# A change to a kernel

A Trainium2 kernel in raw Bass. Each change is traced through the code before it is run; then its result is given, and at the end why.

## The inputs

The reference program's inputs, by name, type and shape:

~~~text
L0_attn_x: float32 [4, 512, 128]
L0_attn_W_in: float32 [128, 512]
L0_attn_conv_w: float32 [256, 4]
L0_attn_conv_b: float32 [256]
L0_attn_W_x: float32 [256, 33]
L0_attn_dt_w: float32 [256]
L0_attn_dt_b: float32 [256]
L0_attn_A_log: float32 [256, 16]
L0_attn_D: float32 [256]
L0_attn_W_out: float32 [256, 128]
L0_ffn_Wp: float32 [128, 128]
L0_ffn_bp: float32 [128]
L0_ffn_We: float32 [8, 128, 128]
L0_ffn_be: float32 [8, 128]
L0_ffn_Vg: float32 [8, 128, 64]
L0_c: float32 [4, 128]
L0_wmod: float32 [128, 768]
~~~

## The kernel

This version passes the check below. Parts that the changes do not touch are left out, as marked.

~~~python
from contextlib import ExitStack
import numpy as np
import concourse.bass as bass
from concourse import mybir
ALU = mybir.AluOpType
ACT = mybir.ActivationFunctionType
AX = mybir.AxisListType.X
F32 = mybir.dt.float32
BF16 = mybir.dt.bfloat16
P = 128
NB = 4
T = 512
NT = T // P
DI = 256
NH = DI // P
NS = 16
KC = 4
NE = 8
RV = 64
NP3 = 3
NPART = NS * NP3 + NP3
C_AT = 64
EPS = 1e-5
SMALL = {"selE": NE, "conv_b": NH, "dt_w": NH, "dt_b": NH, "D": NH, "A_log": NH * NS, "conv_w": NH * KC, "low": 8, "sel": NS + 1, "tri": NE * NE}
EARLY = ["vec_ln1", "act_rstd1", "vec_xn1", "pe_xT", "act_hT"]
HEAD = EARLY + ["pe_x0", "pe_x1", "act_x0", "act_x1", "vec_c0", "act_t0", "vec_x0", "vec_c1", "act_t1", "vec_x1",
                "pe_ssm", "act_hi", "vec_u", "act_mid", "sp_c", "vec_parts", "pe_delta", "act_soft", "vec_soft",
                "soft_sum", "soft_add", "delta_x"]
LEAD = {"vec_ln1": -6, "act_rstd1": -5, "vec_xn1": -4, "pe_xT": -2, "act_hT": -2,
        "pe_x0": 0, "act_x0": 0, "vec_c0": 0.5, "pe_x1": 0.6, "act_x1": 0.6, "act_t0": 1, "vec_c1": 1, "pe_z0": 1,
        "vec_x0": 2, "act_t1": 2, "act_z0": 2, "vec_z0": 2, "vec_x1": 2, "pe_z1": 3, "act_z1": 3, "vec_z1": 3,
        "pe_ssm": 4, "act_hi": 4, "sp_c": 4, "vec_u": 5, "act_mid": 6, "vec_parts": 7, "pe_delta": 8, "act_soft": 8,
        "vec_soft": 9, "soft_sum": 9.5, "soft_add": 10, "delta_x": 11}
LAG = {"vec_y": 1, "pool_g": 2, "pe_wout": 5.4, "vec_x2": 5.6, "act_rstd2": 6.6, "vec_xn2": 7.4, "pe_xT2": 9, "act_h2T": 9,
       "pe_r0": 10, "act_r0": 10, "pe_r1": 11, "act_r1": 11, "pe_r2": 12, "act_r2": 12, "pe_r3": 13, "act_r3": 13,
       "vec_clamp": 14, "act_sqrt": 15, "vec_gate1": 16, "act_gexp": 17, "vec_gate2": 18, "pe_wT": 20, "act_wT": 20,
       "pe_o": 21}
for _e in range(NE):
    LAG |= {f"pe_b{_e}": 21 + _e, f"vec_h{_e}": 21 + _e}
    if _e >= 2:
        LAG[f"pe_a{_e - 2}"] = 21 + _e
LAG |= {f"pe_a{NE - 2}": 29, f"pe_a{NE - 1}": 30, "vec_out": 31, "pool_out": 31, "sp_out": 31}
FIT = [0.95, 0.75, 0.48]
SETUP = {"pe_z0": 0, "pe_z1": 0, "act_z0": 0, "vec_z0": 0, "act_z1": 0, "vec_z1": 0, "pe_gate0": 4, "pe_gate1": 4, "vec_gates": 5, "pool_wog": 6, "pe_V0": 8, "pe_V1": 8, "vec_V": 9}
def plan():
    steps = [[] for _ in range(NB * NS)]
    for name, n in SETUP.items():
        steps[n].append((name, 0))
    for q in range(NB - 1):
        fit = FIT[q]
        for name, n in LAG.items():
            steps[NS * (q + 1) + int(n * fit)].append((name, q))
    for q in range(1, NB):
        for name, n in LEAD.items():
            steps[max(NS * (q - 1) + int(n), 0)].append((name, q))
    order = [("modulate", 0)] + [(name, 0) for name in HEAD] + [("first", 0)]
    for s, pieces in enumerate(steps):
        order += [("scan", s), *pieces]
    return order + [("last", 0)] + [(name, NB - 1) for name in LAG]
C_AHEAD = 4
AHEAD = 3
BEHIND = 3
NG = 3
W9_AT = 32
def bank_plan(order, shared_banks):
    uses, turn = {}, []
    for name, q in order:
        if name in shared_banks:
            count, sem, per, first = shared_banks[name]
            for i in range(count):
                k = len(turn)
                before = turn[k - NG] if k >= NG else None
                uses.setdefault((name, q), []).append((k % NG, before))
                turn.append((sem, per * q + first + i))
    return uses
def adaln_mamba_experts(nc, x, W_in, smalls, W_x, W_out, We_Wp, be_bp, VgT, cT, wmod, eye, C_dram, out):
    order = plan()
    with ExitStack() as ctx:
        def sb(name, shape, dt=F32):
            return ctx.enter_context(nc.sbuf_tensor(name, shape, dt))
        def ps(name, shape):
            return ctx.enter_context(nc.psum_tensor(name, shape, F32))
        ND, NX, NHB, NPB, NC, NW = 4, 4, 4, 4, 5, 3
        def sem(name):
            return ctx.enter_context(nc.semaphore(name))
# ... lines 86 to 89 left out
        (c_in, wm_in, ident_in, small_in, win_in, wx_in, wo_in, v_in, w9_in, b9_in) = map(sem, (
            "c_in", "wm_in", "ident_in", "small_in", "win_in", "wx_in", "wo_in", "v_in", "w9_in",
            "b9_in"))
# ... lines 93 to 103 left out
            "xT_done", "hT_ready", "x_done", "z_done", "xin_ready", "tap_done", "conv_done",
            "xth_ready", "xconv_ready", "zth_ready", "zgate_ready"))
        (ssm_done, C_rows_ready, C_stored, hi_ready, rest_ready, mid_ready, parts_ready, delta_done,
         dabs_ready, softin_half, softin_ready, dexp_ready, dw1_ready, dcor_ready, dlog_ready,
         dsum_ready, delta_ready, dx_ready) = map(sem, (
            "ssm_done", "C_rows_ready", "C_stored", "hi_ready", "rest_ready", "mid_ready",
            "parts_ready", "delta_done", "dabs_ready", "softin_half", "softin_ready", "dexp_ready",
            "dw1_ready", "dcor_ready", "dlog_ready", "dsum_ready", "delta_ready", "dx_ready"))
        (Bps_ready, dA_half, dA_ready, dBx_ready, scan_done, prod_ready, nsum_done) = map(sem, (
            "Bps_ready", "dA_half", "dA_ready", "dBx_ready", "scan_done", "prod_ready",
            "nsum_done"))
        (y_ready, yg_ready, wout_done, x2_ready, xT2_done, h2T_ready) = map(sem, (
            "y_ready", "yg_ready", "wout_done", "x2_ready", "xT2_done", "h2T_ready"))
# ... lines 117 to 122 left out
            "gs_ready", "gr_ready", "rw_ready", "msk_ready", "keep_ready", "fw_ready", "sw_ready",
            "swz_ready", "rsw_ready", "w_ready", "w_hi_ready", "w_part0", "w_rest_ready",
            "w_mid_ready", "w_part1", "w_parts_ready", "wT_done", "wTp_ready", "wT_ready"))
        (o_start, b_done, wh_ready, a_done, acc_ready, out_ready, stored) = map(sem, (
            "o_start", "b_done", "wh_ready", "a_done", "acc_ready", "out_ready", "stored"))
        normT_done = [xT_done, xT2_done]
        shared_banks = {
            "pe_xT": (1, hT_ready, 1, 1), "pe_x0": (1, conv_done, 2, 1), "pe_x1": (1, conv_done, 2, 2),
            "pe_z0": (1, zgate_ready, 2, 1), "pe_z1": (1, zgate_ready, 2, 2), "pe_ssm": (1, rest_ready, 1, 1),
            "pe_delta": (1, softin_ready, 1, 1), "pe_wout": (1, x2_ready, 1, 1), "pe_xT2": (1, h2T_ready, 1, 1),
            "pe_wT": (1, wT_ready, 1, 1), **{f"pe_b{e}": (1, wh_ready, NE, e + 1) for e in range(NE)},
            "pe_gate0": (1, gates_read, 2, 1), "pe_gate1": (1, gates_read, 2, 2),
            "pe_V0": (1, M_ready, 2, 1), "pe_V1": (1, M_ready, 2, 2),
# ... lines 136 to 138 left out
        Win = sb("Win", [P, 2 * DI])
# ... lines 140 to 144 left out
        convb, dtw, dtb, Dsk = (part_of[k] for k in ("conv_b", "dt_w", "dt_b", "D"))
# ... lines 146 to 153 left out
        A = sb("A", [P, NH, NS])
        Wo = sb("Wo", [P, NH, P])
        Wog = sb("Wog", [P, NB, NH, P])
        W9 = sb("W9", [P, (NE + 1) * P])
        b9 = sb("b9", [W9_AT + NE + 1, P])
        V = sb("V", [RV, NE, P])
        M = sb("M", [P, NE, P])
        c_sb = sb("c_sb", [P, NB])
        c_th = sb("c_th", [P, NB])
# ... lines 163 to 166 left out
        mod1 = sb("mod1", [P, 4, NB])
# ... lines 168 to 174 left out
        lnv = sb("lnv", [P, 2, NT])
        rstd = sb("rstd", [P, 2, NT])
        xn = sb("xn", [P, 2, NT, P])
        hT = sb("hT", [P, T])
        h2T = sb("h2T", [P, NB, T])
        xch = sb("xch", [P, NH, T])
        th = sb("th", [P, NH, T])
        xconv = sb("xconv", [P, 2, NH, T])
# ... lines 183 to 186 left out
        dexp = sb("dexp", [P, NH, T])
        drel = sb("drel", [P, NH, T])
        dlog = sb("dlog", [P, NH, T])
        dw1 = sb("dw1", [P, NH, T])
        delta = sb("delta", [P, 2, NH, T])
        dx = sb("dx", [P, 2, NH, T])
# ... lines 193 to 225 left out
        wT9_all = sb("wT9_all", [P, T])
        wT9 = wT9_all[0:W9_AT + NE + 1, :]
        wh = sb("wh", [P, NW, T])
        graw = wT9_all
        acc = sb("acc", [P, NT, P])
        gsgn = acc[:, :, :].rearrange("p j o -> p (j o)")
        Bps = [ps(f"Bps{i}", [P, T]) for i in range(2)]
        Yps = ps("Yps", [P, NH, T])
        Ops = ps("Ops", [P, T])
        G = [ps(f"G{i}", [P, T]) for i in range(NG)]
# ... lines 236 to 248 left out
        def _(sp):
            for dst, src, landed in loads:
                sp.dma_start(dst, src).then_inc(landed, 16)
            def load_C(s):
                sp.wait_ge(C_stored, 16 * (s // NS + 1))
                if s >= NC:
                    sp.wait_ge(prod_ready, s - NC + 1)
                sp.dma_start(C_sb[:, s % NC], C_dram[s // NS, s % NS].partition_broadcast(P)
                             ).then_inc(C_in[s % NC], 16)
            for name, q in order:
                if name == "sp_c":
                    sp.wait_ge(C_rows_ready, q + 1)
                    sp.dma_start(C_dram[q], C_rows).then_inc(C_stored, 16)
                elif name == "first":
                    for s in range(C_AHEAD):
                        load_C(s)
                elif name == "scan":
                    if q + C_AHEAD <= last_s:
                        load_C(q + C_AHEAD)
                elif name == "sp_out":
                    sp.wait_ge(out_ready, q + 1)
                    sp.dma_start(out[q].rearrange("(j p) i -> p j i", p=P), x_sb[:, q]).then_inc(stored, 16)
            sp.wait_ge(stored, 16 * NB)
        def soft_sum(eng, q):
            eng.wait_ge(dcor_ready, q + 1)
            eng.wait_ge(dlog_ready, q + 1)
            eng.tensor_tensor(dlog[:, :, :], dlog[:, :, :], dw1[:, :, :], ALU.subtract).then_inc(dsum_ready, 1)
        def soft_add(eng, q):
            eng.wait_ge(dsum_ready, q + 1)
            eng.wait_ge(softin_ready, q + 1)
            if q >= 2:
                eng.wait_ge(dA_ready, NS * (q - 1))
            eng.tensor_tensor(delta[:, q % 2], dlog[:, :, :], drel[:, :, :], ALU.add).then_inc(delta_ready, 1)
        def delta_x(eng, q):
            eng.wait_ge(delta_ready, q + 1)
            eng.wait_ge(xconv_ready, 2 * (q + 1))
            if q >= 2:
                eng.wait_ge(dBx_ready, NS * (q - 1))
            eng.tensor_tensor(dx[:, q % 2], delta[:, q % 2], xconv[:, q % 2], ALU.mult).then_inc(dx_ready, 1)
        @block.gpsimd
        def _(pool):
            pool.memset(w41[:, :, :], 0.0).then_inc(w41_clear, 1)
            pool.wait_ge(w41_clear, 1)
            pool.memset(w41[:, :, W9_AT + NE:], 1.0).then_inc(w41_one, 1)
            for i in range(ND):
                pool.memset(dA[:, i, :, 0:1], 0.0).then_inc(reset_ready, 1)
            pool.wait_ge(small_in, 16)
            pool.tensor_copy(sel[:, :], selc).then_inc(sel_ready, 1)
            pool.tensor_copy(selE[:, :], part_of["selE"]).then_inc(sel_ready, 1)
            pool.wait_ge(wo_in, 16)
            pool.tensor_scalar(Wo[:, :, :], Wo[:, :, :], 0.5, 1.0, ALU.mult, ALU.mult).then_inc(Woh_ready, 1)
            for name, q in order:
                if name == "scan":
                    s = q
                    pool.wait_ge(scan_done, s + 1)
                    pool.wait_ge(C_in[s % NC], 16 * (s // NC + 1))
                    if s >= NPB:
                        pool.wait_ge(nsum_done, s - NPB + 1)
                    pool.tensor_tensor(prod[:, s % NPB], hs[:, s % NHB],
                                       C_sb[:, s % NC].unsqueeze(1).to_broadcast([P, NH, T]),
                                       ALU.mult).then_inc(prod_ready, 1)
                elif name == "pool_wog":
                    pool.wait_ge(gates_ready, 2)
                    pool.wait_ge(Woh_ready, 1)
                    for b in range(NB):
                        pool.tensor_tensor(Wog[:, b], Wo[:, :, :],
                                           gate[:, b, 0].unsqueeze(1).to_broadcast([P, NH, P]),
                                           ALU.mult).then_inc(Wog_ready, 1)
                elif name == "soft_sum" and q > 0:
                    soft_sum(pool, q)
                elif name == "soft_add" and q > 0:
                    soft_add(pool, q)
                elif name == "delta_x" and q > 0:
                    delta_x(pool, q)
                elif name == "pool_g":
                    pool.wait_ge(y_ready, 2 * (q + 1))
                    pool.wait_ge(zgate_ready, 2 * (q + 1))
                    if q > 0:
                        pool.wait_ge(wout_done, q)
                    pool.tensor_tensor(y2[:, :, :], y2[:, :, :], zz[:, q % 2], ALU.mult).then_inc(yg_ready, 1)
                elif name == "pool_out":
                    pool.wait_ge(acc_ready, q + 1)
                    pool.tensor_tensor(x_sb[:, q], acc[:, :, :], x_sb[:, q], ALU.add).then_inc(out_ready, 1)
        @block.scalar
        def _(act):
            act.preload_act_table_set("natural_log_exp_and_others")
            act.wait_ge(c_in, 16)
            act.activation(c_th[:, :], c_sb[:, :], ACT.Exp, scale=-1.0).then_inc(cth_ready, 1)
            act.wait_ge(small_in, 16)
            act.activation(convbh[:, :], convb[:, :], ACT.Copy, scale=0.5).then_inc(convbh_ready, 1)
            act.activation(Ae[:, :, :], Al[:, :, :], ACT.Exp).then_inc(Ae_ready, 1)
            def exps(s):
                q, n = divmod(s, NS)
                act.wait_ge(delta_ready, q + 1)
                act.wait_ge(A_ready, 1)
                act.wait_ge(reset_ready, ND)
                if s >= ND:
                    act.wait_ge(scan_done, s - ND + 1)
                for h in range(NH):
                    act.activation(dA[:, s % ND, h, 1:T], delta[:, q % 2, h, 1:T], ACT.Exp,
                                   scale=A[:, h, n:n + 1]).then_inc(dA_half if h == 0 else dA_ready, 1)
            def rstd_of(which, q):
                act.wait_ge(stats_ready[which], NT * (q + 1))
                if q > 0:
                    act.wait_ge(rstd_ready[which], q)
                act.activation(lnv[:, which], mv[:, which, :, 1], ACT.Ln, bias=low[:, 2:3]).then_inc(lnv_ready[which], 1)
                act.wait_ge(lnv_ready[which], q + 1)
                if q > 0:
                    act.wait_ge(xn_ready[which], NT * q)
                act.activation(rstd[:, which], lnv[:, which], ACT.Exp, scale=-0.5).then_inc(rstd_ready[which], 1)
            for name, q in order:
                g = banks.get(("pe_" + name[4:], q)) if name.startswith("act_") else None
# ... lines 361 to 366 left out
                elif name == "modulate":
                    act.wait_ge(mod_done, 1)
                    act.copy(mod[:, :, :], Yps[:, 0, 0:16].rearrange("p (k b) -> p k b", k=4)).then_inc(mod_ready, 1)
                    act.activation(mod1[:, :, :], Yps[:, 0, 0:16].rearrange("p (k b) -> p k b", k=4), ACT.Identity,
                                   bias=1.0).then_inc(mod_ready, 1)
                elif name == "act_rstd1":
                    rstd_of(0, q)
                elif name == "act_rstd2":
                    rstd_of(1, q)
                elif name == "act_hT":
                    g = banks[("pe_xT", q)]
                    act.wait_ge(xT_done, q + 1)
                    act.wait_ge(mod_ready, 2)
                    if q > 0:
                        act.wait_ge(x_done, 2 * q)
                        act.wait_ge(z_done, 2 * q)
                    act.activation(hT[:, :], G[g[0][0]][:, :], ACT.Identity, scale=mod1[:, 1, q:q + 1],
                                   bias=mod[:, 0, q:q + 1]).then_inc(hT_ready, 1)
                elif name == "act_h2T":
                    g = banks[("pe_xT2", q)]
                    act.wait_ge(xT2_done, q + 1)
                    act.activation(h2T[:, q], G[g[0][0]][:, :], ACT.Identity, scale=mod1[:, 3, q:q + 1],
                                   bias=mod[:, 2, q:q + 1]).then_inc(h2T_ready, 1)
                elif name in ("act_x0", "act_x1"):
                    h = int(name[-1])
                    k = 2 * q + h
                    act.wait_ge(x_done, k + 1)
                    act.wait_ge(taps_ready, 1)
                    act.wait_ge(convbh_ready, 1)
# ... lines 396 to 424 left out
                elif name == "act_mid":
                    act.wait_ge(rest_ready, q + 1)
                    if q > 0:
                        act.wait_ge(parts_ready, q)
                    act.copy(mid[0:NPART, :], rest).then_inc(mid_ready, 1)
                elif name == "act_soft":
                    g = G[banks[("pe_delta", q)][0][0]]
                    act.wait_ge(delta_done, q + 1)
                    if q > 0:
                        act.wait_ge(dcor_ready, q)
                    for h in range(NH):
                        act.activation(dexp[:, h], g[:, :], ACT.Abs, scale=dtw[:, h:h + 1],
                                       bias=dtb[:, h:h + 1]).then_inc(dabs_ready, 1)
                    if q > 0:
                        act.wait_ge(delta_ready, q)
                    for h in range(NH):
                        act.activation(drel[:, h], g[:, :], ACT.Relu, scale=dtw[:, h:h + 1], bias=dtb[:, h:h + 1]
                                       ).then_inc(softin_half if h == 0 else softin_ready, 1)
                    act.wait_ge(dabs_ready, 2 * (q + 1))
                    act.activation(dexp[:, :, :], dexp[:, :, :], ACT.Exp, scale=-1.0).then_inc(dexp_ready, 1)
                    act.wait_ge(dexp_ready, q + 1)
                    if q > 0:
                        act.wait_ge(delta_ready, q)
                    act.activation(dlog[:, :, :], dexp[:, :, :], ACT.Ln, bias=1.0).then_inc(dlog_ready, 1)
                elif name[:5] == "act_r":
                    j = int(name[-1])
                    for i in range(2):
# ... lines 452 to 455 left out
                        for e in range(4):
                            act.activation(G[g[i][0]][:, e * P:(e + 1) * P], G[g[i][0]][:, e * P:(e + 1) * P], ACT.Square,
                                           accum_out=r2[:, q, j, 4 * i + e:4 * i + e + 1]
                                           ).then_inc(sq_some if e < 3 else sq_done, 1)
                elif name == "act_sqrt":
                    act.wait_ge(clamp_ready, q + 1)
# ... lines 462 to 468 left out
                elif name == "act_gexp":
                    act.wait_ge(gd_ready, q + 1)
                    if q > 0:
                        act.wait_ge(rw_ready, q)
                    act.activation(ge[:, :, :], gd[:, :, :], ACT.Exp).then_inc(ge_ready, 1)
                elif name == "act_wT":
                    g = G[g[0][0]]
                    act.wait_ge(wT_done, q + 1)
                    if q > 0:
                        act.wait_ge(b_done, NE * q)
                        act.wait_ge(o_start, q)
                    act.copy(wTp[:, :], g[0:NP3 * NE, :]).then_inc(wTp_ready, 1)
                    act.copy(wT9[W9_AT:, :], g[W9_AT:W9_AT + NE + 1, :]).then_inc(wT_ready, 1)
        @block.vector
        def _(vec):
            vec.wait_ge(c_in, 16)
            vec.wait_ge(cth_ready, 1)
            vec.tensor_scalar(c_h[:, :], c_th[:, :], 1.0, None, ALU.add).then_inc(ch_ready, 1)
            vec.wait_ge(ch_ready, 1)
            vec.reciprocal(c_th[:, :], c_h[:, :]).then_inc(csig_ready, 1)
            vec.wait_ge(csig_ready, 1)
            vec.tensor_tensor(c_s[:, :], c_th[:, :], c_sb[:, :], ALU.mult).then_inc(cs_ready, 1)
            vec.wait_ge(small_in, 16)
            vec.tensor_scalar(taps[:, :, :], conv_w, 0.5, None, ALU.mult).then_inc(taps_ready, 1)
            vec.wait_ge(Ae_ready, 1)
            vec.tensor_scalar(A[:, :, :], Ae[:, :, :], -1.0, None, ALU.mult).then_inc(A_ready, 1)
            def dbx(s):
                q = s // NS
                vec.wait_ge(Bps_ready, s + 1)
                vec.wait_ge(dx_ready, q + 1)
                if s >= NX:
                    vec.wait_ge(scan_done, s - NX + 1)
                vec.tensor_tensor(dBx[:, s % NX], dx[:, q % 2], Bps[s % 2][:, :].unsqueeze(1).to_broadcast([P, NH, T]),
                                  ALU.mult).then_inc(dBx_ready, 1)
            def stats_of(which, q, src):
                if q > 0:
                    vec.wait_ge(bn_ready[which], NT * q)
                    vec.wait_ge(stats_ready[which], NT * q)
                for j in range(NT):
                    vec.bn_stats(stats[:, which, j], src[:, q, j]).then_inc(bn_ready[which], 1)
                if q > 0:
                    vec.wait_ge(rstd_ready[which], q)
                    vec.wait_ge(xn_ready[which], NT * q)
                for j in range(NT):
                    vec.wait_ge(bn_ready[which], NT * q + j + 1)
                    vec.bn_aggr(mv[:, which, j], stats[:, which, j]).then_inc(stats_ready[which], 1)
            def norm_of(which, q, src):
                vec.wait_ge(rstd_ready[which], q + 1)
                vec.wait_ge(stats_ready[which], NT * (q + 1))
                if q > 0:
                    vec.wait_ge(normT_done[which], q)
                for j in range(NT):
                    vec.tensor_scalar(xn[:, which, j], src[:, q, j], mv[:, which, j, 0:1], rstd[:, which, j:j + 1],
                                      ALU.subtract, ALU.mult).then_inc(xn_ready[which], 1)
            for name, q in order:
# ... lines 524 to 545 left out
                elif name in ("vec_c0", "vec_c1"):
# ... lines 547 to 550 left out
                    for i in range(1, KC):
                        if k > 0 or i > 1:
                            vec.wait_ge(tap_done, 2 * k + i - 1)
                        vec.scalar_tensor_tensor(xch[:, h, i:], g[:, :T - i], taps[:, h, KC - 1 - i:KC - i],
                                                 xch[:, h, i:], ALU.mult, ALU.add
                                                 ).then_inc(tap_done if i < KC - 1 else conv_done, 1)
                elif name in ("vec_x0", "vec_x1"):
                    h = int(name[-1])
                    k = 2 * q + h
                    vec.wait_ge(xth_ready, k + 1)
                    if q >= 2:
                        vec.wait_ge(y_ready, 2 * (q - 1))
                        vec.wait_ge(dx_ready, q - 1)
                    vec.scalar_tensor_tensor(xconv[:, q % 2, h], th[:, h], 1.0, xch[:, h], ALU.add,
                                             ALU.mult).then_inc(xconv_ready, 1)
                elif name in ("vec_z0", "vec_z1"):
                    h = int(name[-1])
# ... lines 568 to 574 left out
                elif name == "vec_u":
                    g = banks[("pe_ssm", q)]
                    vec.wait_ge(hi_ready, q + 1)
                    if q > 0:
                        vec.wait_ge(mid_ready, q)
                        vec.wait_ge(parts_ready, q)
                    vec.scalar_tensor_tensor(rest, hi[0:NPART, :], low[0:NPART, 0:1],
                                             G[g[0][0]][0:NPART, :], ALU.mult, ALU.add).then_inc(rest_ready, 1)
                elif name == "vec_parts":
                    vec.wait_ge(mid_ready, q + 1)
                    if q >= 2:
                        vec.wait_ge(Bps_ready, NS * (q - 1))
                        vec.wait_ge(delta_done, q - 1)
                    vec.scalar_tensor_tensor(parts[0:NPART, q % 2], mid[0:NPART, :], low[0:NPART, 1:2],
                                             rest, ALU.mult, ALU.add).then_inc(parts_ready, 1)
                elif name == "vec_soft":
                    vec.wait_ge(dexp_ready, q + 1)
                    if q > 0:
                        vec.wait_ge(dsum_ready, q)
                    vec.tensor_scalar(dw1[:, :, :], dexp[:, :, :], 1.0, None, ALU.add).then_inc(dw1_ready, 1)
                    vec.wait_ge(dw1_ready, q + 1)
                    vec.scalar_tensor_tensor(dw1[:, :, :].rearrange("p h t -> p (h t)"),
                                             dw1[:, :, :].rearrange("p h t -> p (h t)"), -1.0,
                                             dexp[:, :, :].rearrange("p h t -> p (h t)"), ALU.add, ALU.subtract
                                             ).then_inc(dcor_ready, 1)
                elif name == "soft_sum" and q == 0:
                    soft_sum(vec, q)
                elif name == "soft_add" and q == 0:
                    soft_add(vec, q)
                elif name == "delta_x" and q == 0:
                    delta_x(vec, q)
                elif name == "vec_gates":
                    for i in range(2):
                        b = banks[(f"pe_gate{i}", 0)][0][0]
# ... lines 609 to 612 left out
                        vec.wait_ge(gates_read, i + 1)
                        vec.tensor_scalar(gsgn, graw[:, :], 0.0, 2.0, ALU.is_ge, ALU.mult).then_inc(gsgn_twice, 1)
                        vec.wait_ge(gsgn_twice, i + 1)
                        vec.tensor_scalar(gsgn, gsgn, -1.0, None, ALU.add).then_inc(gsgn_ready, 1)
# ... lines 617 to 737 left out
        def _(pe):
            def shared(name, q, i=0):
                bank, before = banks[(name, q)][i]
                if before is not None:
                    pe.wait_ge(*before)
                return G[bank]
            def bcast_B(s):
                q, n = divmod(s, NS)
                pe.wait_ge(parts_ready, q + 1)
                pe.wait_ge(sel_ready, 2)
                if s >= 2:
                    pe.wait_ge(dBx_ready, s - 1)
                pe.matmul(Bps[s % 2][:, :], sel[0:NPART, n:n + 1].to_broadcast([NPART, P]), parts[0:NPART, q % 2], start=True, stop=True
                          ).then_inc(Bps_ready, 1)
            def nsum(s):
                q, n = divmod(s, NS)
                pe.wait_ge(prod_ready, s + 1)
                if n == 0:
                    pe.wait_ge(mod_ready, 2)
                    if q > 0:
                        pe.wait_ge(y_ready, 2 * q)
                for h in range(NH):
                    mm = pe.matmul(Yps[:, h], ident[:, :], prod[:, s % NPB, h], start=(n == 0), stop=(n == NS - 1))
                mm.then_inc(nsum_done, 1)
# ... lines 762 to 767 left out
            for name, q in order:
# ... lines 769 to 785 left out
                elif name == "pe_xT2":
                    g = shared(name, q)
                    pe.wait_ge(xn_ready[1], NT * (q + 1))
                    for j in range(NT):
                        mm = pe.transpose(g[:, j * P:(j + 1) * P], xn[:, 1, j], ident[:, :])
                    mm.then_inc(xT2_done, 1)
                elif name in ("pe_x0", "pe_x1"):
                    h = int(name[-1])
                    g = shared(name, q)
                    pe.wait_ge(hT_ready, q + 1)
                    pe.wait_ge(win_in, 16)
                    pe.matmul(g[:, :], Win[:, h * P:(h + 1) * P], hT[:, :], start=True, stop=True).then_inc(x_done, 1)
                elif name in ("pe_z0", "pe_z1"):
                    h = int(name[-1])
                    g = shared(name, q)
                    pe.matmul(g[:, :], Win[:, DI + h * P:DI + (h + 1) * P], hT[:, :], start=True, stop=True
                              ).then_inc(z_done, 1)
                elif name == "pe_ssm":
                    g = shared(name, q)
                    pe.wait_ge(wx_in, 16)
                    pe.wait_ge(xconv_ready, 2 * (q + 1))
                    for h in range(NH):
                        mm = pe.matmul(g[0:C_AT + NS, :], Wx[:, h], xconv[:, q % 2, h], start=(h == 0), stop=(h == NH - 1))
                    mm.then_inc(ssm_done, 1)
                elif name == "pe_delta":
                    g = shared(name, q)
# ... lines 812 to 848 left out
                elif name == "pe_wT":
# ... lines 850 to 853 left out
                    for j in range(NT):
                        mm = pe.transpose(g[0:W9_AT + NE + 1, j * P:(j + 1) * P], w41[:, j], ident[:, :])
                    mm.then_inc(wT_done, 1)
                elif name == "pe_o":
                    pe.wait_ge(w9_in, 16)
                    pe.wait_ge(b9_in, 16)
                    pe.wait_ge(wT_ready, q + 1)
                    pe.wait_ge(h2T_ready, q + 1)
                    if q > 0:
                        pe.wait_ge(acc_ready, q)
                    for j in range(NT):
                        pe.matmul(Ops[:, j * P:(j + 1) * P], h2T[:, q, j * P:(j + 1) * P], W9[:, NE * P:],
                                  start=(j == 0), stop=False, skip_group_check=True)
                        mm = pe.matmul(Ops[:, j * P:(j + 1) * P], wT9[W9_AT:, j * P:(j + 1) * P], b9[W9_AT:, :],
                                       start=False, stop=False, skip_group_check=True)
                    mm.then_inc(o_start, 1)
                elif name[:4] == "pe_b":
                    e = int(name[-1])
                    g = shared(name, q)
                    pe.wait_ge(wTp_ready, q + 1)
                    pe.matmul(g[:, :], selE[0:NP3 * NE, e:e + 1].to_broadcast([NP3 * NE, P]), wTp[:, :], start=True,
                              stop=True).then_inc(b_done, 1)
                elif name[:4] == "pe_a":
                    e = int(name[-1])
                    pe.wait_ge(wh_ready, NE * q + e + 1)
                    for j in range(NT):
                        mm = pe.matmul(Ops[:, j * P:(j + 1) * P], wh[:, (NE * q + e) % NW, j * P:(j + 1) * P], W9[:, e * P:(e + 1) * P],
                                       start=False, stop=(e == NE - 1), skip_group_check=True)
                    mm.then_inc(a_done, 1)
def kernel(L0_attn_x, L0_attn_W_in, L0_attn_conv_w, L0_attn_conv_b, L0_attn_W_x, L0_attn_dt_w, L0_attn_dt_b,
# ... lines 884 to 886 left out
    def halves(a):
        return a.reshape(NH, P).T
# ... lines 889 to 926 left out
    for name, a in arrays.items():
        a = np.ascontiguousarray(a)
        ins["in_" + name] = a
        args.append(nc.dram_tensor("in_" + name, a.shape, mybir.dt.from_np(a.dtype), kind="ExternalInput").ap())
    out = nc.dram_tensor("out", (NB, T, P), F32, kind="ExternalOutput").ap()
    C_dram = nc.dram_tensor("C_dram", (NB, NS, T), F32, kind="Internal").ap()
# ... lines 933 to 935 left out
~~~

## The check

Each version is built for the chip and then run in the instruction-level simulator with its race detector on. The run must end, and the outputs must be finite and agree with the reference within bounds. A version can fail by a data race, a semaphore race, a deadlock, NaN or inf, wrong values, a read of memory that it has not written, or a refusal by the build. The simulator fills memory that was never written with NaN and refuses most reads of bytes that still belong to an earlier tile. The race detector takes semaphore waits and drains, with what follows from them, as order. Queue order serves between TensorE's matmuls and transposes, except in the row-tile case below; on another engine it does not order a compute instruction's write after an earlier compute instruction's read, whatever the distance. It also counts as data races, when nothing orders them, two engines on one PSUM bank and 32-partition quadrant, reads included; two matmuls from different row tiles of one tiling mode into one bank and quadrant; and two Pool instructions in which different Q7 cores both read or both write the same 16 partitions, the cores being counted from each operand's start partition. A wait on an engine's compute instruction covers its earlier compute instructions. Most reads of SBUF or PSUM bytes last written under another tensor's name are refused, padding included.

## Change 1, to the kernel above

~~~diff
--- before.py
+++ after.py
@@ -23,25 +23,31 @@
 EPS = 1e-5
 SMALL = {"selE": NE, "conv_b": NH, "dt_w": NH, "dt_b": NH, "D": NH, "A_log": NH * NS, "conv_w": NH * KC, "low": 8, "sel": NS + 1, "tri": NE * NE}
 EARLY = ["vec_ln1", "act_rstd1", "vec_xn1", "pe_xT", "act_hT"]
-HEAD = EARLY + ["pe_x0", "pe_x1", "act_x0", "act_x1", "vec_c0", "act_t0", "vec_x0", "vec_c1", "act_t1", "vec_x1",
-                "pe_ssm", "act_hi", "vec_u", "act_mid", "sp_c", "vec_parts", "pe_delta", "act_soft", "vec_soft",
-                "soft_sum", "soft_add", "delta_x"]
+HEAD = [(name, 0) for name in EARLY] + [("vec_ln1", 1), ("pe_x0", 0), ("pe_x1", 0), ("act_rstd1", 1), ("vec_xn1", 1)] + [
+    (name, 0) for name in (
+        "act_x0", "vec_c0", "act_x1", "act_t0", "vec_x0", "vec_c1", "act_t1", "vec_x1",
+        "pe_z0", "pe_ssm", "pe_z1", "act_z0", "vec_z0", "act_z1", "vec_z1", "act_hi", "vec_u", "act_mid", "sp_c")] + [
+    ("pe_xT", 1), ("act_hT", 1)] + [
+    (name, 0) for name in (
+        "vec_parts", "pe_delta", "act_soft0", "act_soft1", "vec_soft0", "soft_sum0", "soft_add0", "delta_x0",
+        "vec_soft1", "soft_sum1", "soft_add1", "delta_x1")] + [("first", 0)]
 LEAD = {"vec_ln1": -6, "act_rstd1": -5, "vec_xn1": -4, "pe_xT": -2, "act_hT": -2,
         "pe_x0": 0, "act_x0": 0, "vec_c0": 0.5, "pe_x1": 0.6, "act_x1": 0.6, "act_t0": 1, "vec_c1": 1, "pe_z0": 1,
         "vec_x0": 2, "act_t1": 2, "act_z0": 2, "vec_z0": 2, "vec_x1": 2, "pe_z1": 3, "act_z1": 3, "vec_z1": 3,
-        "pe_ssm": 4, "act_hi": 4, "sp_c": 4, "vec_u": 5, "act_mid": 6, "vec_parts": 7, "pe_delta": 8, "act_soft": 8,
-        "vec_soft": 9, "soft_sum": 9.5, "soft_add": 10, "delta_x": 11}
+        "pe_ssm": 4, "act_hi": 4, "sp_c": 4, "vec_u": 5, "act_mid": 6, "vec_parts": 7, "pe_delta": 8, "act_soft0": 8,
+        "act_soft1": 8, "vec_soft0": 9, "vec_soft1": 9, "soft_sum0": 9.5, "soft_add0": 9.5, "soft_sum1": 10,
+        "soft_add1": 10, "delta_x0": 11, "delta_x1": 11}
 LAG = {"vec_y": 1, "pool_g": 2, "pe_wout": 5.4, "vec_x2": 5.6, "act_rstd2": 6.6, "vec_xn2": 7.4, "pe_xT2": 9, "act_h2T": 9,
        "pe_r0": 10, "act_r0": 10, "pe_r1": 11, "act_r1": 11, "pe_r2": 12, "act_r2": 12, "pe_r3": 13, "act_r3": 13,
-       "vec_clamp": 14, "act_sqrt": 15, "vec_gate1": 16, "act_gexp": 17, "vec_gate2": 18, "pe_wT": 20, "act_wT": 20,
-       "pe_o": 21}
+       "pe_o": 14, "vec_clamp": 14, "act_sqrt": 15, "vec_gate1": 16, "act_gexp": 17, "vec_gate2": 18, "pe_wT": 20,
+       "act_wT": 20, "pe_bias": 21}
 for _e in range(NE):
     LAG |= {f"pe_b{_e}": 21 + _e, f"vec_h{_e}": 21 + _e}
     if _e >= 2:
         LAG[f"pe_a{_e - 2}"] = 21 + _e
 LAG |= {f"pe_a{NE - 2}": 29, f"pe_a{NE - 1}": 30, "vec_out": 31, "pool_out": 31, "sp_out": 31}
 FIT = [0.95, 0.75, 0.48]
-SETUP = {"pe_z0": 0, "pe_z1": 0, "act_z0": 0, "vec_z0": 0, "act_z1": 0, "vec_z1": 0, "pe_gate0": 4, "pe_gate1": 4, "vec_gates": 5, "pool_wog": 6, "pe_V0": 8, "pe_V1": 8, "vec_V": 9}
+SETUP = {"pe_gate0": 5, "pe_gate1": 5, "vec_gates": 5, "pool_wog": 6, "pe_V0": 7, "pe_V1": 7, "vec_V": 7}
 def plan():
     steps = [[] for _ in range(NB * NS)]
     for name, n in SETUP.items():
@@ -52,8 +58,9 @@
             steps[NS * (q + 1) + int(n * fit)].append((name, q))
     for q in range(1, NB):
         for name, n in LEAD.items():
-            steps[max(NS * (q - 1) + int(n), 0)].append((name, q))
-    order = [("modulate", 0)] + [(name, 0) for name in HEAD] + [("first", 0)]
+            if (name, q) not in HEAD:
+                steps[NS * (q - 1) + int(n)].append((name, q))
+    order = [("modulate", 0)] + HEAD
     for s, pieces in enumerate(steps):
         order += [("scan", s), *pieces]
     return order + [("last", 0)] + [(name, NB - 1) for name in LAG]
@@ -104,10 +111,10 @@
             "xT_done", "hT_ready", "x_done", "z_done", "xin_ready", "tap_done", "conv_done",
             "xth_ready", "xconv_ready", "zth_ready", "zgate_ready"))
         (ssm_done, C_rows_ready, C_stored, hi_ready, rest_ready, mid_ready, parts_ready, delta_done,
-         dabs_ready, softin_half, softin_ready, dexp_ready, dw1_ready, dcor_ready, dlog_ready,
+         dabs_ready, softin_ready, dexp_ready, dw1_ready, dcor_ready, dlog_ready,
          dsum_ready, delta_ready, dx_ready) = map(sem, (
             "ssm_done", "C_rows_ready", "C_stored", "hi_ready", "rest_ready", "mid_ready",
-            "parts_ready", "delta_done", "dabs_ready", "softin_half", "softin_ready", "dexp_ready",
+            "parts_ready", "delta_done", "dabs_ready", "softin_ready", "dexp_ready",
             "dw1_ready", "dcor_ready", "dlog_ready", "dsum_ready", "delta_ready", "dx_ready"))
         (Bps_ready, dA_half, dA_ready, dBx_ready, scan_done, prod_ready, nsum_done) = map(sem, (
             "Bps_ready", "dA_half", "dA_ready", "dBx_ready", "scan_done", "prod_ready",
@@ -123,13 +130,13 @@
             "gs_ready", "gr_ready", "rw_ready", "msk_ready", "keep_ready", "fw_ready", "sw_ready",
             "swz_ready", "rsw_ready", "w_ready", "w_hi_ready", "w_part0", "w_rest_ready",
             "w_mid_ready", "w_part1", "w_parts_ready", "wT_done", "wTp_ready", "wT_ready"))
-        (o_start, b_done, wh_ready, a_done, acc_ready, out_ready, stored) = map(sem, (
-            "o_start", "b_done", "wh_ready", "a_done", "acc_ready", "out_ready", "stored"))
+        (bias_done, b_done, wh_ready, a_done, acc_ready, out_ready, stored) = map(sem, (
+            "bias_done", "b_done", "wh_ready", "a_done", "acc_ready", "out_ready", "stored"))
         normT_done = [xT_done, xT2_done]
         shared_banks = {
             "pe_xT": (1, hT_ready, 1, 1), "pe_x0": (1, conv_done, 2, 1), "pe_x1": (1, conv_done, 2, 2),
             "pe_z0": (1, zgate_ready, 2, 1), "pe_z1": (1, zgate_ready, 2, 2), "pe_ssm": (1, rest_ready, 1, 1),
-            "pe_delta": (1, softin_ready, 1, 1), "pe_wout": (1, x2_ready, 1, 1), "pe_xT2": (1, h2T_ready, 1, 1),
+            "pe_delta": (1, softin_ready, 2, 2), "pe_wout": (1, x2_ready, 1, 1), "pe_xT2": (1, h2T_ready, 1, 1),
             "pe_wT": (1, wT_ready, 1, 1), **{f"pe_b{e}": (1, wh_ready, NE, e + 1) for e in range(NE)},
             "pe_gate0": (1, gates_read, 2, 1), "pe_gate1": (1, gates_read, 2, 2),
             "pe_V0": (1, M_ready, 2, 1), "pe_V1": (1, M_ready, 2, 2),
@@ -156,7 +163,6 @@
         Wog = sb("Wog", [P, NB, NH, P])
         W9 = sb("W9", [P, (NE + 1) * P])
         b9 = sb("b9", [W9_AT + NE + 1, P])
-        V = sb("V", [RV, NE, P])
         M = sb("M", [P, NE, P])
         c_sb = sb("c_sb", [P, NB])
         c_th = sb("c_th", [P, NB])
@@ -175,7 +181,7 @@
         lnv = sb("lnv", [P, 2, NT])
         rstd = sb("rstd", [P, 2, NT])
         xn = sb("xn", [P, 2, NT, P])
-        hT = sb("hT", [P, T])
+        hT = sb("hT", [P, 2, T])
         h2T = sb("h2T", [P, NB, T])
         xch = sb("xch", [P, NH, T])
         th = sb("th", [P, NH, T])
@@ -226,6 +232,7 @@
         wT9_all = sb("wT9_all", [P, T])
         wT9 = wT9_all[0:W9_AT + NE + 1, :]
         wh = sb("wh", [P, NW, T])
+        V = wh[0:RV, 0:NE * P // T].rearrange("r w (e i) -> r (w e) i", i=P)
         graw = wT9_all
         acc = sb("acc", [P, NT, P])
         gsgn = acc[:, :, :].rearrange("p j o -> p (j o)")
@@ -269,22 +276,25 @@
                     sp.wait_ge(out_ready, q + 1)
                     sp.dma_start(out[q].rearrange("(j p) i -> p j i", p=P), x_sb[:, q]).then_inc(stored, 16)
             sp.wait_ge(stored, 16 * NB)
-        def soft_sum(eng, q):
-            eng.wait_ge(dcor_ready, q + 1)
-            eng.wait_ge(dlog_ready, q + 1)
-            eng.tensor_tensor(dlog[:, :, :], dlog[:, :, :], dw1[:, :, :], ALU.subtract).then_inc(dsum_ready, 1)
-        def soft_add(eng, q):
-            eng.wait_ge(dsum_ready, q + 1)
-            eng.wait_ge(softin_ready, q + 1)
+        def soft_sum(eng, q, h):
+            k = NH * q + h
+            eng.wait_ge(dcor_ready, k + 1)
+            eng.wait_ge(dlog_ready, k + 1)
+            eng.tensor_tensor(dlog[:, h], dlog[:, h], dw1[:, h], ALU.subtract).then_inc(dsum_ready, 1)
+        def soft_add(eng, q, h):
+            k = NH * q + h
+            eng.wait_ge(dsum_ready, k + 1)
+            eng.wait_ge(softin_ready, k + 1)
             if q >= 2:
                 eng.wait_ge(dA_ready, NS * (q - 1))
-            eng.tensor_tensor(delta[:, q % 2], dlog[:, :, :], drel[:, :, :], ALU.add).then_inc(delta_ready, 1)
-        def delta_x(eng, q):
-            eng.wait_ge(delta_ready, q + 1)
-            eng.wait_ge(xconv_ready, 2 * (q + 1))
+            eng.tensor_tensor(delta[:, q % 2, h], dlog[:, h], drel[:, h], ALU.add).then_inc(delta_ready, 1)
+        def delta_x(eng, q, h):
+            k = NH * q + h
+            eng.wait_ge(delta_ready, k + 1)
+            eng.wait_ge(xconv_ready, k + 1)
             if q >= 2:
                 eng.wait_ge(dBx_ready, NS * (q - 1))
-            eng.tensor_tensor(dx[:, q % 2], delta[:, q % 2], xconv[:, q % 2], ALU.mult).then_inc(dx_ready, 1)
+            eng.tensor_tensor(dx[:, q % 2, h], delta[:, q % 2, h], xconv[:, q % 2, h], ALU.mult).then_inc(dx_ready, 1)
         @block.gpsimd
         def _(pool):
             pool.memset(w41[:, :, :], 0.0).then_inc(w41_clear, 1)
@@ -314,12 +324,12 @@
                         pool.tensor_tensor(Wog[:, b], Wo[:, :, :],
                                            gate[:, b, 0].unsqueeze(1).to_broadcast([P, NH, P]),
                                            ALU.mult).then_inc(Wog_ready, 1)
-                elif name == "soft_sum" and q > 0:
-                    soft_sum(pool, q)
-                elif name == "soft_add" and q > 0:
-                    soft_add(pool, q)
-                elif name == "delta_x" and q > 0:
-                    delta_x(pool, q)
+                elif name[:-1] == "soft_sum" and q > 0:
+                    soft_sum(pool, q, int(name[-1]))
+                elif name[:-1] == "soft_add" and q > 0:
+                    soft_add(pool, q, int(name[-1]))
+                elif name[:-1] == "delta_x" and q > 0:
+                    delta_x(pool, q, int(name[-1]))
                 elif name == "pool_g":
                     pool.wait_ge(y_ready, 2 * (q + 1))
                     pool.wait_ge(zgate_ready, 2 * (q + 1))
@@ -339,12 +349,12 @@
             act.activation(Ae[:, :, :], Al[:, :, :], ACT.Exp).then_inc(Ae_ready, 1)
             def exps(s):
                 q, n = divmod(s, NS)
-                act.wait_ge(delta_ready, q + 1)
                 act.wait_ge(A_ready, 1)
                 act.wait_ge(reset_ready, ND)
                 if s >= ND:
                     act.wait_ge(scan_done, s - ND + 1)
                 for h in range(NH):
+                    act.wait_ge(delta_ready, NH * q + h + 1)
                     act.activation(dA[:, s % ND, h, 1:T], delta[:, q % 2, h, 1:T], ACT.Exp,
                                    scale=A[:, h, n:n + 1]).then_inc(dA_half if h == 0 else dA_ready, 1)
             def rstd_of(which, q):
@@ -377,10 +387,10 @@
                     g = banks[("pe_xT", q)]
                     act.wait_ge(xT_done, q + 1)
                     act.wait_ge(mod_ready, 2)
-                    if q > 0:
-                        act.wait_ge(x_done, 2 * q)
-                        act.wait_ge(z_done, 2 * q)
-                    act.activation(hT[:, :], G[g[0][0]][:, :], ACT.Identity, scale=mod1[:, 1, q:q + 1],
+                    if q >= 2:
+                        act.wait_ge(x_done, 2 * (q - 1))
+                        act.wait_ge(z_done, 2 * (q - 1))
+                    act.activation(hT[:, q % 2], G[g[0][0]][:, :], ACT.Identity, scale=mod1[:, 1, q:q + 1],
                                    bias=mod[:, 0, q:q + 1]).then_inc(hT_ready, 1)
                 elif name == "act_h2T":
                     g = banks[("pe_xT2", q)]
@@ -427,25 +437,23 @@
                     if q > 0:
                         act.wait_ge(parts_ready, q)
                     act.copy(mid[0:NPART, :], rest).then_inc(mid_ready, 1)
-                elif name == "act_soft":
+                elif name in ("act_soft0", "act_soft1"):
+                    h = int(name[-1])
+                    k = NH * q + h
                     g = G[banks[("pe_delta", q)][0][0]]
                     act.wait_ge(delta_done, q + 1)
                     if q > 0:
-                        act.wait_ge(dcor_ready, q)
-                    for h in range(NH):
-                        act.activation(dexp[:, h], g[:, :], ACT.Abs, scale=dtw[:, h:h + 1],
-                                       bias=dtb[:, h:h + 1]).then_inc(dabs_ready, 1)
-                    if q > 0:
-                        act.wait_ge(delta_ready, q)
-                    for h in range(NH):
-                        act.activation(drel[:, h], g[:, :], ACT.Relu, scale=dtw[:, h:h + 1], bias=dtb[:, h:h + 1]
-                                       ).then_inc(softin_half if h == 0 else softin_ready, 1)
-                    act.wait_ge(dabs_ready, 2 * (q + 1))
-                    act.activation(dexp[:, :, :], dexp[:, :, :], ACT.Exp, scale=-1.0).then_inc(dexp_ready, 1)
-                    act.wait_ge(dexp_ready, q + 1)
-                    if q > 0:
-                        act.wait_ge(delta_ready, q)
-                    act.activation(dlog[:, :, :], dexp[:, :, :], ACT.Ln, bias=1.0).then_inc(dlog_ready, 1)
+                        act.wait_ge(dcor_ready, k + 1 - NH)
+                    act.activation(dexp[:, h], g[:, :], ACT.Abs, scale=dtw[:, h:h + 1],
+                                   bias=dtb[:, h:h + 1]).then_inc(dabs_ready, 1)
+                    act.wait_ge(dabs_ready, k + 1)
+                    act.activation(dexp[:, h], dexp[:, h], ACT.Exp, scale=-1.0).then_inc(dexp_ready, 1)
+                    if q > 0:
+                        act.wait_ge(delta_ready, k + 1 - NH)
+                    act.activation(drel[:, h], g[:, :], ACT.Relu, scale=dtw[:, h:h + 1], bias=dtb[:, h:h + 1]
+                                   ).then_inc(softin_ready, 1)
+                    act.wait_ge(dexp_ready, k + 1)
+                    act.activation(dlog[:, h], dexp[:, h], ACT.Ln, bias=1.0).then_inc(dlog_ready, 1)
                 elif name[:5] == "act_r":
                     j = int(name[-1])
                     for i in range(2):
@@ -476,7 +484,7 @@
                     act.wait_ge(wT_done, q + 1)
                     if q > 0:
                         act.wait_ge(b_done, NE * q)
-                        act.wait_ge(o_start, q)
+                        act.wait_ge(bias_done, q)
                     act.copy(wTp[:, :], g[0:NP3 * NE, :]).then_inc(wTp_ready, 1)
                     act.copy(wT9[W9_AT:, :], g[W9_AT:W9_AT + NE + 1, :]).then_inc(wT_ready, 1)
         @block.vector
@@ -495,7 +503,7 @@
             def dbx(s):
                 q = s // NS
                 vec.wait_ge(Bps_ready, s + 1)
-                vec.wait_ge(dx_ready, q + 1)
+                vec.wait_ge(dx_ready, NH * (q + 1))
                 if s >= NX:
                     vec.wait_ge(scan_done, s - NX + 1)
                 vec.tensor_tensor(dBx[:, s % NX], dx[:, q % 2], Bps[s % 2][:, :].unsqueeze(1).to_broadcast([P, NH, T]),
@@ -560,7 +568,7 @@
                     vec.wait_ge(xth_ready, k + 1)
                     if q >= 2:
                         vec.wait_ge(y_ready, 2 * (q - 1))
-                        vec.wait_ge(dx_ready, q - 1)
+                        vec.wait_ge(dx_ready, NH * (q - 1))
                     vec.scalar_tensor_tensor(xconv[:, q % 2, h], th[:, h], 1.0, xch[:, h], ALU.add,
                                              ALU.mult).then_inc(xconv_ready, 1)
                 elif name in ("vec_z0", "vec_z1"):
@@ -587,22 +595,22 @@
                         vec.wait_ge(delta_done, q - 1)
                     vec.scalar_tensor_tensor(parts[0:NPART, q % 2], mid[0:NPART, :], low[0:NPART, 1:2],
                                              rest, ALU.mult, ALU.add).then_inc(parts_ready, 1)
-                elif name == "vec_soft":
-                    vec.wait_ge(dexp_ready, q + 1)
-                    if q > 0:
-                        vec.wait_ge(dsum_ready, q)
-                    vec.tensor_scalar(dw1[:, :, :], dexp[:, :, :], 1.0, None, ALU.add).then_inc(dw1_ready, 1)
-                    vec.wait_ge(dw1_ready, q + 1)
-                    vec.scalar_tensor_tensor(dw1[:, :, :].rearrange("p h t -> p (h t)"),
-                                             dw1[:, :, :].rearrange("p h t -> p (h t)"), -1.0,
-                                             dexp[:, :, :].rearrange("p h t -> p (h t)"), ALU.add, ALU.subtract
+                elif name in ("vec_soft0", "vec_soft1"):
+                    h = int(name[-1])
+                    k = NH * q + h
+                    vec.wait_ge(dexp_ready, k + 1)
+                    if q > 0:
+                        vec.wait_ge(dsum_ready, k + 1 - NH)
+                    vec.tensor_scalar(dw1[:, h], dexp[:, h], 1.0, None, ALU.add).then_inc(dw1_ready, 1)
+                    vec.wait_ge(dw1_ready, k + 1)
+                    vec.scalar_tensor_tensor(dw1[:, h], dw1[:, h], -1.0, dexp[:, h], ALU.add, ALU.subtract
                                              ).then_inc(dcor_ready, 1)
-                elif name == "soft_sum" and q == 0:
-                    soft_sum(vec, q)
-                elif name == "soft_add" and q == 0:
-                    soft_add(vec, q)
-                elif name == "delta_x" and q == 0:
-                    delta_x(vec, q)
+                elif name[:-1] == "soft_sum" and q == 0:
+                    soft_sum(vec, q, int(name[-1]))
+                elif name[:-1] == "soft_add" and q == 0:
+                    soft_add(vec, q, int(name[-1]))
+                elif name[:-1] == "delta_x" and q == 0:
+                    delta_x(vec, q, int(name[-1]))
                 elif name == "vec_gates":
                     for i in range(2):
                         b = banks[(f"pe_gate{i}", 0)][0][0]
@@ -794,11 +802,11 @@
                     g = shared(name, q)
                     pe.wait_ge(hT_ready, q + 1)
                     pe.wait_ge(win_in, 16)
-                    pe.matmul(g[:, :], Win[:, h * P:(h + 1) * P], hT[:, :], start=True, stop=True).then_inc(x_done, 1)
+                    pe.matmul(g[:, :], Win[:, h * P:(h + 1) * P], hT[:, q % 2], start=True, stop=True).then_inc(x_done, 1)
                 elif name in ("pe_z0", "pe_z1"):
                     h = int(name[-1])
                     g = shared(name, q)
-                    pe.matmul(g[:, :], Win[:, DI + h * P:DI + (h + 1) * P], hT[:, :], start=True, stop=True
+                    pe.matmul(g[:, :], Win[:, DI + h * P:DI + (h + 1) * P], hT[:, q % 2], start=True, stop=True
                               ).then_inc(z_done, 1)
                 elif name == "pe_ssm":
                     g = shared(name, q)
@@ -856,17 +864,19 @@
                     mm.then_inc(wT_done, 1)
                 elif name == "pe_o":
                     pe.wait_ge(w9_in, 16)
-                    pe.wait_ge(b9_in, 16)
-                    pe.wait_ge(wT_ready, q + 1)
                     pe.wait_ge(h2T_ready, q + 1)
                     if q > 0:
                         pe.wait_ge(acc_ready, q)
                     for j in range(NT):
                         pe.matmul(Ops[:, j * P:(j + 1) * P], h2T[:, q, j * P:(j + 1) * P], W9[:, NE * P:],
                                   start=(j == 0), stop=False, skip_group_check=True)
+                elif name == "pe_bias":
+                    pe.wait_ge(b9_in, 16)
+                    pe.wait_ge(wT_ready, q + 1)
+                    for j in range(NT):
                         mm = pe.matmul(Ops[:, j * P:(j + 1) * P], wT9[W9_AT:, j * P:(j + 1) * P], b9[W9_AT:, :],
                                        start=False, stop=False, skip_group_check=True)
-                    mm.then_inc(o_start, 1)
+                    mm.then_inc(bias_done, 1)
                 elif name[:4] == "pe_b":
                     e = int(name[-1])
                     g = shared(name, q)
~~~

### Trace

1. Hunks in order.
 - HEAD becomes a list of pairs that includes layer-norm pieces of q=1 and the z pieces of q=0. LEAD splits the soft pieces by half. In LAG `pe_o` moves from 21 to 14 and `pe_bias` appears at 21. SETUP changes. `FIT` is untouched.
 - `plan()` skips pairs already in HEAD.
 - Semaphores: `softin_half` goes, `o_start` becomes `bias_done`, and `pe_delta` frees its bank at `softin_ready` 2q+2.
 - `V` becomes a view of `wh`. `hT` gets two slots.
 - `soft_sum`, `soft_add`, `delta_x`, `exps`, `act_soft*`, `vec_soft*`, `dbx` and `vec_x*` count per half.
 - `act_hT`, `pe_x*` and `pe_z*` use `q % 2`. `act_wT` waits `bias_done`. `pe_o` is split into an h2T part and `pe_bias`.

2. HEAD and banks. PE uses the banks in the order xT(0) k0, x0 k1, x1 k2, z0 k3, ssm k4, z1 k5, xT(1) k6, delta k7.
 - With NG=3, z0 waits `hT_ready` 1, ssm waits `conv_done` 1, z1 waits `conv_done` 2, xT(1) waits `zgate_ready` 1, and delta waits `rest_ready` 1.
 - Each producer stands earlier in HEAD than the piece that needs it: `vec_c0` and `vec_c1` precede ssm and z1, `vec_z0` precedes `pe_xT` of 1, and `vec_u` precedes `pe_delta`.
 - `vec_ln1` of 1 waits `rstd_ready` 1 and `xn_ready` 4, both from pieces of q=0 that come earlier in HEAD. No cycle here.
 - In `plan()`, the negative LEAD entries for q=1 are all in HEAD. For q=2 the smallest index is 16-6=10. Indices are valid.

3. hT slots. Can `act_hT` overwrite a slot still being read?
 - q=0 writes slot 0 and q=1 writes slot 1, both first uses. q=2 waits `x_done` 2 and `z_done` 2, which are all four reads of slot 0 by q=0. q=3 waits 4 and 4.
 - `pe_z*` has no `hT_ready` wait, but `pe_x0` of the same q is ahead of it on PE and blocks on it. Closed.

4. Soft halves, with k=2q+h.
 - `act_soft0` at q=1 has k=2. It waits `dcor_ready` 1, the last read of dexp half 0 by q=0. The Exp waits `dabs_ready` 3. The Relu waits `delta_ready` 1, which covers the old drel and dlog reads. The Ln waits `dexp_ready` 3.
 - `vec_soft0` waits `dsum_ready` 1 before it rewrites dw1. `soft_add` at q=2 waits `dA_ready` 16, and `dcor_ready` 5 through `soft_sum` covers the earlier VectorE `delta_x` of q=0.
 - The last k is 7. `dbx` waits `dx_ready` 2(q+1), both halves. `exps` waits 2q+h+1.
 - `pe_delta` is released at `softin_ready` 2q+2, which is both halves. On ACT, waiting on the second Relu covers the earlier Abs reads of G. Closed.

5. V inside wh. `NE * P // T` = 1024/512 = 2, so the view is `wh[0:64, 0:2]`, and (w e) merges since the w step 512 is 4×128. The shape [64, 8, 128] is unchanged.
 - Who overwrites it? `vec_h0` of q=0 lands at step 16+int(19.95)=35, while `pe_V*` are at step 7. `vec_h` consumes `pe_b`'s bank. Its wait lines are left out; if it waits `b_done`, that covers the earlier PE V matmuls.
 - The name under which it is read is still `wh`. Space: V saves 4096 B per partition and hT adds 2048 B. No fault shown.

6. `pe_o` placement. Question: does `pe_o` of q come behind the work that raises `acc_ready` to q? It keeps:
 `if q > 0: pe.wait_ge(acc_ready, q)`.
 Steps are `NS * (q + 1) + int(n * fit)`.
 - q=0, fit 0.95: `pe_o` 16+13=29, `pe_bias` 16+19=35, `pe_a5` (n=28) 16+26=42, `pe_a6` (n=29) 16+27=43, `pe_a7` (n=30) 16+28=44, `vec_out` (n=31) 16+29=45.
 - q=1, fit 0.75: `pe_o` 32+int(10.5)=42.
 - In step 42, q=0 pieces are appended first, so PE meets `pe_a5` of 0, then `pe_o` of 1, and only later `pe_a6` of 0 (step 43) and `pe_a7` of 0 (step 44).
 - `pe_o` of 1 therefore blocks PE until `acc_ready` ≥ 1.

7. Who raises `acc_ready`? The body of `vec_out` is left out. Its use is printed: `pool_out` waits `acc_ready` q+1 and adds `acc` into `x_sb`. `acc` is the result drained from `Ops`, whose group ends with `stop=(e == NE - 1)`, that is `pe_a7`.
 - So `vec_out` of 0 needs the eighth `a_done`, which `pe_a7` produces behind the blocked `pe_o` on the same PE queue.
 - TensorE MATMULs, by the Trainium skill's TensorE page, start and complete in program order, and only LDWEIGHTS is pulled ahead. Nothing lets `pe_a6` pass a blocked wait.
 - PE waits for VectorE, and VectorE waits for PE's later instructions. A cycle.
 - If `acc_ready` could come earlier, `pe_o` of 1 with `start=(j == 0)` would clear the bank's written bits in the middle of q=0's accumulation (the Trainium skill's PSUM page), so the sums would be wrong anyway.

8. Was this safe before? At n=21, `pe_o` of 1 stood at 32+int(15.75)=47, behind `vec_out` of 0 at 45. The move to 14 is what inverts the order. Other q:
 - q=2, fit 0.48: `pe_o` 48+6=54. `pe_a7` of 1 is 32+int(22.5)=54, appended before it. Fine, and `vec_out` of 1 at 55 is on VectorE, not behind PE's wait.
 - q=3 runs after all of it. Fine.
 Only q=1 fails.

9. `pe_bias`: `act_wT` waits `bias_done` q before it rewrites wT9, and `bias_done` comes after the bias reads of that q. It stands ahead of every `pe_a` of its q. No fault.

10. Weighing. The halves, hT slots, banks and V view close or show no fault in the printed lines. The inverted `pe_o` of q=1 against `pe_a6`/`pe_a7` of q=0 is fixed by queue order and holds on every schedule. Forecast: PE stalls at `acc_ready` 1, VectorE stalls at `vec_out` of 0, and the run never ends.

Verdict before the run: it deadlocks (chance of passing: 3 in 100).

### Result

The version deadlocked.

~~~text
DeadlockException: Deadlock detected!
simulate(): machine quiescent with 21 timeline(s) still parked — deadlock:
  Core 0: DVE waits for PE, PE waits for DVE.
  Core 0: DVE is stuck at I-2361 (EventSemaphore, just before kernel.py:509): Bps_ready (Sem181) is 46 and must be >= 47. PE I-3422 (Matmult, kernel.py:758) would add 1, but comes 5 instructions after I-3415, where PE is stuck; 17 more instructions would add to it.
  Core 0: PE is stuck at I-3415 (Matmult, kernel.py:871): acc_ready (Sem231) is 0 and must be >= 1. DVE I-2403 (TensorTensor, kernel.py:742) would add 1, but comes 25 instructions after I-2361, where DVE is stuck; 3 more instructions would add to it.
  Core 0: ACT is stuck at I-1313 (EventSemaphore, just before kernel.py:358): scan_done (Sem185) is 43 and must be >= 44. DVE I-2366 (TensorScalarPtr, kernel.py:543) would add 1, but comes 3 instructions after I-2361, where DVE is stuck; 20 more instructions would add to it.
  Core 0: SP is stuck at I-215 (DMACopy, kernel.py:263): prod_ready (Sem186) is 43 and must be >= 44. PL I-522 (TensorTensor, kernel.py:317) would add 1, but comes 1 instruction after I-521, where PL is stuck; 20 more instructions would add to it.
  Core 0: 
~~~

## Trying a fix

Steps 6 and 7 found this fault. PE I-3415 is the first matmul of `pe_o` of q=1, waiting for `acc_ready` 1; DVE I-2403 would add it, 25 instructions after I-2361, where DVE needs the 47th `Bps_ready` from I-3422, behind PE's stall. The message's end is cut.

~~~diff
--- before.py
+++ after.py
@@ -40,5 +40,5 @@
 LAG = {"vec_y": 1, "pool_g": 2, "pe_wout": 5.4, "vec_x2": 5.6, "act_rstd2": 6.6, "vec_xn2": 7.4, "pe_xT2": 9, "act_h2T": 9,
        "pe_r0": 10, "act_r0": 10, "pe_r1": 11, "act_r1": 11, "pe_r2": 12, "act_r2": 12, "pe_r3": 13, "act_r3": 13,
-       "pe_o": 14, "vec_clamp": 14, "act_sqrt": 15, "vec_gate1": 16, "act_gexp": 17, "vec_gate2": 18, "pe_wT": 20,
+       "pe_o": 18, "vec_clamp": 14, "act_sqrt": 15, "vec_gate1": 16, "act_gexp": 17, "vec_gate2": 18, "pe_wT": 20,
        "act_wT": 20, "pe_bias": 21}
 for _e in range(NE):
~~~

With 18, `pe_o` of q=1 stands at 32+int(13.5)=45, behind `vec_out` of 0, which is appended first in that step; 17 would give 44, too early. For q=2 it is 56 against 55, and q=3 runs last. `pe_o` stays split and ahead of `pe_wT` and `pe_bias`. No bank turn or space total changes. What remains is a fault in the last third of the run, such as in left-out lines, that the stall hid. Chance of passing: 90 in 100.

The patched version passed the check.

The pass confirms that `pe_o` at 45 and 56 clears the stall and that no further fault shows in the simulator; the patched version was not run on a chip. The patch cures the order and keeps `pe_o` and `pe_bias` apart. It gives up most of the head start: for q=0, 1 and 2, `pe_o` stood 6, 5 and 4 steps ahead of `pe_bias` and now stands 2 ahead in each. q=0 moves from 29 to 33 without needing it. Placing only q=1 and q=2 later in `plan()` would keep q=0 at 29 (not run).

## Why change 1 failed

An engine's wait must not depend on work queued behind it on the same engine, even by way of another engine. The code and the message give this rule. Before the change, `"pe_o": 21` put q=1 at 47 and q=2 at 48+int(10.08)=58, both behind the `vec_out` of the batch before. A chip would hang too: the Trainium skill's hang page names unsatisfiable semaphore waits, and its TensorE page keeps MATMULs in program order.

The trace in hindsight. The forecast of a deadlock was right, decided by step 6. Step 8, "Only q=1 fails", is contradicted by the printed numbers: PE parked in step 42 with 46 broadcasts done, and VectorE stood at `dbx(46)` before scan 43. By that pattern PE parked in step 54 has 58 broadcasts, and `dbx(58)` blocks VectorE before `vec_out` of 1 at 55, so q=2 deadlocks as well (not run). The patched version puts that piece at 56, which mends it too. Step 10, "VectorE stalls at `vec_out` of 0", is false: it stalls earlier, at `dbx(46)`. Step 7's need for `pe_a7` rests on the left-out `vec_out` body, and step 5 on left-out `vec_h` lines; the pass of the patched version settles step 5 for the simulator. Step 4's "the last read of dexp half 0" holds for VectorE only: the `Ln` on ACT reads dexp too, and `dcor_ready` does not cover it. The `delta_ready` wait in `exps` does, through `dsum_ready` and `dlog_ready`, so the step's conclusion stands.

To carry over. When a piece that waits is moved earlier in a step-scheduled queue, recompute its step for every batch's fit, and check that the increment it awaits does not need, even through another engine's per-step wait for a broadcast, work issued behind it.
